# A change to a kernel

A Trainium2 kernel in raw Bass. Each change is traced through the code before it is run; then its result is given, and at the end why.

## The inputs

From the reference program:

~~~python
kernel_name = 'mk_vit_tower_d1_tok_img256_r4_5ad12a'
~~~

The reference program's inputs, by name, type and shape:

~~~text
x: float32 [2, 64, 64, 64]
L0_tok_bases: float32 [64, 3]
L0_tok_W_spline: float32 [64, 192]
L0_tok_b_spline: float32 [64]
L0_tok_W_base: float32 [64, 64]
L0_tok_b_base: float32 [64]
L0_attn_g: float32 []
L0_attn_W_uv: float32 [64, 384]
L0_attn_b_uv: float32 [384]
L0_attn_gamma: float32 [2, 128]
L0_attn_beta: float32 [2, 128]
L0_attn_W_o: float32 [128, 64]
L0_attn_b_o: float32 [64]
L0_ffn_ln1_w: float32 [64]
L0_ffn_ln2_w: float32 [64]
L0_ffn_wq: float32 [64, 64]
L0_ffn_wk: float32 [32, 64]
L0_ffn_wv: float32 [32, 64]
L0_ffn_wo: float32 [64, 64]
L0_ffn_router_w: float32 [8, 64]
L0_ffn_w1: float32 [8, 170, 64]
L0_ffn_w2: float32 [8, 64, 170]
L0_ffn_w3: float32 [8, 170, 64]
~~~

## The kernel

This version passes the check below. Parts that the changes do not touch are left out, as marked.

~~~python
from contextlib import ExitStack
import numpy as np
import concourse.bass as bass
from concourse import mybir
F32 = mybir.dt.float32
F32R = mybir.dt.float32r
BF16 = mybir.dt.bfloat16
ALU = mybir.AluOpType
ACT = mybir.ActivationFunctionType
AX = mybir.AxisListType
P = 128
BATCH, SEQ, C = 2, 4096, 64
TILES = BATCH * SEQ // P
BT = SEQ // P
CH = 512
CT = CH // P
CHUNKS = SEQ // CH
GH = 128
NH, NKV, HD = 4, 2, 16
QKV = (NH + 2 * NKV) * HD
ROPED = (NH + NKV) * HD
Q_PARTS = (0, 0, 1, 0, 2, 1)
K_PARTS = (0, 1, 0, 2, 0, 1)
STACK = len(Q_PARTS) * HD
SHIFT = 3
VW = 32
NE, TOPK, EHID = 8, 2, 170
HIDDEN = NE * EHID
HM = -(-HIDDEN // P)
LN_EPS, RMS_EPS, NORM_EPS = 1e-5, 1e-6, 1e-5
def bcast(ap, axis, n):
    a = ap.unsqueeze(axis)
    shape = list(a.shape)
    shape[axis] = n
    return a.broadcast_to(shape)
class Chain:
    def __init__(self, eng, sem):
        self.eng, self.sem, self.n, self.base = eng, sem, 0, None
    def then(self, ins):
        ins.then_inc(self.sem, 1)
        self.n += 1
    def ready(self):
        self.eng.wait_ge(self.sem, self.n if self.base is None else self.base + self.n)
    def enter(self, base):
        self.outer, self.base, self.n = self.n, base, 0
    def leave(self, per, times):
        assert self.n == per, self.n
        self.base, self.n = None, self.outer + per * times
# ... lines 49 to 51 left out
    def sb(self, name, shape, dt=F32):
        return self.ctx.enter_context(self.nc.sbuf_tensor(f"{self.tag}.{name}", shape, dt))
# ... lines 54 to 57 left out
def token_embedding(nc, d, H, XC, scale):
# ... lines 59 to 61 left out
    with ExitStack() as ctx:
# ... lines 63 to 76 left out
        inv = m.sb("inv", [P, TILES])
# ... lines 78 to 188 left out
def gated_attention(nc, d, H, XC, scale, ident):
    PAIRS = BT // 2
    with ExitStack() as ctx:
# ... lines 192 to 216 left out
        pS = m.ps("pS", [P, 4, 512])
        pO = m.ps("pO", [P, 512])
# ... lines 219 to 222 left out
        pair_made = m.sem("pair_made")
        xT_ready = m.sem("xT_ready")
        xT_made = m.sem("xT_made")
# ... lines 226 to 245 left out
        def _(sp):
            for half in (0, C):
                sp.dma_start(wraw[half:half + C, :], d["W_uv"]).then_inc(weights_in, 16)
# ... lines 249 to 253 left out
        def _(pe):
            pe.wait_ge(weights_in, 96)
            pe.wait_ge(split_done, 1)
            with pe.Fori(0, BATCH) as b:
                with pe.Fori(0, CHUNKS) as c:
                    n = b * CHUNKS + c
                    pe.wait_ge(pair_made, n + 1)
                    for t in range(CT):
                        last = pe.transpose(pT[:, t * P:(t + 1) * P], pair[:, t, :], ident[:])
                    last.then_inc(xT_ready, 1)
                    pe.wait_ge(xT_made, n + 1)
# ... lines 265 to 311 left out
        def _(act):
# ... lines 313 to 315 left out
            with act.Fori(0, BATCH) as b:
                with act.Fori(0, CHUNKS) as c:
# ... lines 318 to 323 left out
                    act.activation(uT[:, bass.ds(c * CH, CH)], pU, ACT.Silu, bias=bcol[:, 0:1]).then_inc(uv_made, 1)
                    act.wait_ge(vb_made, n + 2)
                    act.activation(V[:, bass.ds(c * CT, CT), :], vb[:], ACT.Silu).then_inc(uv_made, 1)
# ... lines 327 to 334 left out
        def _(pool):
# ... lines 336 to 339 left out
            pool.tensor_tensor(H[:], H[:], bcast(bo[:], 1, TILES), ALU.add).then_inc(bo_added, 1)
            with pool.Fori(0, BATCH) as b:
                with pool.Fori(0, CHUNKS) as c:
# ... lines 343 to 350 left out
                    pool.tensor_tensor(klo[:, bass.ds(c * CH, CH)], k[:], hi.bitcast(F32),
                                       ALU.subtract).then_inc(k_made, 1)
                    chain.leave(2, 0)
        @block.vector
        def _(dve):
            chain = Chain(dve, dve_chain)
            for credit, many in ((vb_made, 1), (q_made, 1), (relu_made, 2), (gated_made, 1), (h_made, 1)):
                dve.sem_inc(credit, many)
# ... lines 359 to 363 left out
            with dve.Fori(0, BATCH) as b:
                with dve.Fori(0, CHUNKS) as c:
                    n = b * CHUNKS + c
                    chain.enter(n * 4 + 2)
                    tiles = bass.ds(b * BT + c * CT, CT)
# ... lines 369 to 372 left out
                    dve.tensor_tensor(pair[:, :, C:2 * C], xn[:], pair[:, :, 0:C],
                                      ALU.subtract).then_inc(pair_made, 1)
                    dve.wait_ge(xT_ready, n + 1)
                    dve.tensor_copy(xT[:], pT).then_inc(xT_made, 1)
                    dve.wait_ge(proj_ready, 3 * n + 3)
                    dve.wait_ge(uv_made, 2 * n + 1)
                    dve.tensor_tensor(vb[:], pV.rearrange("p (t c) -> p t c", c=GH), bcast(bv[:], 1, CT),
                                      ALU.add).then_inc(vb_made, 1)
# ... lines 381 to 386 left out
                    dve.tensor_tensor(qlo[:, bass.ds(c * CH, CH)], q[:], hi.bitcast(F32),
                                      ALU.subtract).then_inc(q_made, 1)
                    chain.leave(4, 0)
                with dve.Fori(0, CHUNKS) as qb:
# ... lines 391 to 399 left out
                    dve.scalar_tensor_tensor(out=gated[:], in0=pO[:], scalar=1.0 / GH,
                                             in1=uT[:, bass.ds(qb * CH, CH)], op0=ALU.mult,
                                             op1=ALU.mult).then_inc(gated_made, 1)
                    dve.wait_ge(y_ready, n + 1)
                    tiles = bass.ds(b * BT + qb * CT, CT)
                    dve.tensor_tensor(H[:, tiles, :], pY[:, 0:CT * C].rearrange("p (t c) -> p t c", c=C),
                                      H[:, tiles, :], ALU.add).then_inc(h_made, 1)
def normed_input(nc, H, XC, X2, inv_rms):
    with ExitStack() as ctx:
# ... lines 409 to 415 left out
        inv = m.sb("inv", [P, TILES])
# ... lines 417 to 427 left out
        def _(dve):
# ... lines 429 to 431 left out
            dve.tensor_scalar(shifted[:], var[:], LN_EPS, None, ALU.add).then_inc(shifted_made, 1)
            dve.wait_ge(root_made, 1)
            chain.then(dve.reciprocal(inv[:], root[:]))
            chain.ready()
            chain.then(dve.tensor_tensor(X2[:], XC[:], bcast(inv[:], 2, C), ALU.mult))
            chain.then(dve.tensor_tensor(ms[:], var[:], inv[:], ALU.mult))
            chain.ready()
            chain.then(dve.tensor_tensor(ms[:], ms[:], inv[:], ALU.mult))
            chain.ready()
            dve.tensor_scalar(shifted[:], ms[:], RMS_EPS, None, ALU.add).then_inc(shifted_made, 1)
            dve.wait_ge(root_made, 2)
# ... lines 443 to 448 stand in the diff
    with ExitStack() as ctx:
        m = Scope(nc, ctx, "ca")
        wraw = m.sb("wraw", [P, QKV])
        whi = m.sb("whi", [P, QKV], F32R)
        wlo = m.sb("wlo", [P, QKV], F32R)
        woraw = m.sb("woraw", [P, C])
        wohi = m.sb("wohi", [P, C], F32R)
        wolo = m.sb("wolo", [P, C], F32R)
        ln1 = m.sb("ln1", [P, 1])
        cos = m.sb("cos", [P, BT, HD])
        sin = m.sb("sin", [P, BT, HD])
        hx = m.sb("hx", [P, CT, C])
        pair = m.sb("pair", [P, CT, 2 * C])
        xT = m.sb("xT", [P, CH], F32R)
        direct = m.sb("direct", [P, CT, NH + NKV, HD])
        turned = m.sb("turned", [P, CT, NH + NKV, HD])
        QK = m.sb("QK", [P, BT, ROPED])
        KS = m.sb("KS", [P, CT, NKV, STACK], BF16)
# ... lines 467 to 473 stand in the diff
        probs = m.sb("probs", [P, 2, NH, CH])
        peaks = m.sb("peaks", [P, CT, NH, CHUNKS])
        peak = m.sb("peak", [P, CT, NH])
        left = m.sb("left", [P, CT, NH])
        shift = m.sb("shift", [P, CT, NH, SHIFT + 1], BF16)
        oT = m.sb("oT", [P, CH])
        inv = m.sb("inv", [P, CT, NH])
        y = m.sb("y", [P, CT, C])
        ypair = m.sb("ypair", [P, CT, 2 * C])
        yT = m.sb("yT", [P, CH], F32R)
        pS = m.ps("pS", [P, 2, 512])
        pM = m.ps("pM", [P, 4, 512])
        pO = m.ps("pO", [P, 512])
        pX = m.ps("pX", [P, 512])
        pK, pT, pQ = pM[:, 0, :].bitcast(BF16), pM[:, 2, :], pM[:, 3, :]
# ... lines 489 to 491 left out
        pair_made = m.sem("pair_made")
        xT_ready = m.sem("xT_ready")
        xT_made = m.sem("xT_made")
        qkv_ready = m.sem("qkv_ready")
        roped = m.sem("roped")
        v_made = m.sem("v_made")
        ks_made = m.sem("ks_made")
        kT_ready = m.sem("kT_ready")
        kT_made = m.sem("kT_made")
        qs_made = m.sem("qs_made")
        qT_ready = m.sem("qT_ready")
        qT_made = m.sem("qT_made")
        raw_ready = m.sem("raw_ready")
        raw_free = m.sem("raw_free")
        shift_made = m.sem("shift_made")
        shiftT_ready = m.sem("shiftT_ready")
        shiftT_made = m.sem("shiftT_made")
        vs_made = m.sem("vs_made")
        scores_ready = m.sem("scores_ready")
        probs_made = m.sem("probs_made")
        weighed = m.sem("weighed")
        o_copied = m.sem("o_copied")
        oT_ready = m.sem("oT_ready")
        y_made = m.sem("y_made")
        yT_ready = m.sem("yT_ready")
        yT_made = m.sem("yT_made")
        wo_ready = m.sem("wo_ready")
        x3_made = m.sem("x3_made")
# ... lines 520 to 524 left out
        def _(sp):
            for half in (0, C):
                sp.dma_start(wraw[half:half + C, :], d["wqkv"]).then_inc(weights_in, 16)
                sp.dma_start(woraw[half:half + C, :], d["wo"]).then_inc(weights_in, 16)
                sp.dma_start(ln1[half:half + C, :], d["ln1_w"]).then_inc(weights_in, 16)
            sp.dma_start(cos[:], d["cos"]).then_inc(weights_in, 16)
            sp.dma_start(sin[:], d["sin"]).then_inc(weights_in, 16)
        @block.tensor
        def _(pe):
# ... lines 534 to 675 stand in the diff
                s0 = b * FULL
                with act.Fori(0, CHUNKS) as c:
                    n = b * CHUNKS + c
                    gated_wait(roped, n + 1)
# ... lines 680 to 724 stand in the diff
            def gated_wait(sem, value):
                pool.wait_ge(sem, value)
                pool.sem_inc(pool_gate, 1)
            def chained():
                chain.ready()
                if chain.base is not None:
                    pool.sem_inc(pool_gate, 1)
            def stack(src, out, res, parts, signal):
                def block_of(i):
                    return out[:, :, :, i * HD:(i + 1) * HD]
                first = [parts.index(k) for k in range(3)]
                chain.then(pool.tensor_copy(block_of(first[0]), src))
                chained()
                chain.then(pool.tensor_tensor(res, src, block_of(first[0]), ALU.subtract))
                chained()
                chain.then(pool.tensor_copy(block_of(first[1]), res))
                chained()
                chain.then(pool.tensor_tensor(res, res, block_of(first[1]), ALU.subtract))
                chained()
                chain.then(pool.tensor_copy(block_of(first[2]), res))
                for i, k in enumerate(parts):
                    if i not in first:
                        chain.then(pool.tensor_copy(block_of(i), block_of(first[k])))
                chained()
                pool.sem_inc(signal, 1)
            pool.memset(VA[:], 0.0).then_inc(fills_done, 1)
            pool.wait_ge(fills_done, 1)
            pool.memset(KT[STACK:STACK + SHIFT, :, :], 1.0).then_inc(fills_done, 1)
# ... lines 753 to 758 stand in the diff
                with pool.Fori(0, CHUNKS) as c:
# ... lines 760 to 795 stand in the diff
            chain.then(dve.tensor_scalar(wraw[:], wraw[:], ln1[:, 0:1], None, ALU.mult))
            chain.ready()
            split_weights(dve, chain, wraw[:], whi[:], wlo[:])
            split_weights(dve, chain, woraw[:], wohi[:], wolo[:])
            chain.ready()
            dve.sem_inc(split_done, 1)
            SPLITS = chain.n
            PREP = 6
            TAIL = 11
            def gated_wait(sem, value):
                dve.wait_ge(sem, value)
                dve.sem_inc(dve_gate, 1)
            def chained():
                chain.ready()
                dve.sem_inc(dve_gate, 1)
# ... lines 811 to 830 stand in the diff
                    half = HD // 2
                    for lo, hi in ((0, half), (half, 0)):
                        chain.then(dve.tensor_tensor(turned[:, :, :, lo:lo + half], qk[:, :, :, hi:hi + half],
                                                     bcast(sin[:, own, lo:lo + half], 2, NH + NKV), ALU.mult))
                    chained()
                    chain.then(dve.tensor_tensor(QK[:, own, :].rearrange("p t (h e) -> p t h e", e=HD),
# ... lines 837 to 845 stand in the diff
                        gated_wait(raw_ready, 2 * unit + (k + 1))
                        dve.tensor_reduce(peaks[:, t, 2 * k:2 * k + 2, at].rearrange("p h c -> p (h c)"),
                                          pM[:, 2 * k:2 * k + 2, 0:keys], AX.X, ALU.max).then_inc(raw_free, 1)
                def make_shift(qb):
                    gated_wait(raw_free, 2 * (s0 + before(qb + 1)) + 2)
                    chain.then(dve.tensor_reduce(peak[:], peaks[:, :, :, 0:qb + 1], AX.X, ALU.max, negate=True))
                    chained()
                    chain.then(dve.tensor_copy(shift[:, :, :, 0], peak[:]))
                    chained()
                    chain.then(dve.tensor_tensor(left[:], peak[:], shift[:, :, :, 0], ALU.subtract))
                    chained()
                    chain.then(dve.tensor_copy(shift[:, :, :, 1], left[:]))
                    chained()
                    chain.then(dve.tensor_tensor(left[:], left[:], shift[:, :, :, 1], ALU.subtract))
                    chained()
# ... lines 861 to 911 stand in the diff
        square = m.sb("square", [P, TILES, C])
        ms = m.sb("ms", [P, TILES])
        root = m.sb("root", [P, TILES])
        inv = m.sb("inv", [P, TILES])
        rraw = m.sb("rraw", [P, NE])
        rhi = m.sb("rhi", [P, NE], F32R)
# ... lines 918 to 921 left out
        xT = m.sb("xT", [P, CH], F32R)
# ... lines 923 to 936 left out
        pair_made = m.sem("pair_made")
        xT_ready = m.sem("xT_ready")
        xT_made = m.sem("xT_made")
# ... lines 940 to 949 left out
        def _(sp):
            for half in (0, C):
                sp.dma_start(rraw[half:half + C, :], d["router"]).then_inc(weights_in, 16)
                sp.dma_start(ln2[half:half + C, :], d["ln2_w"]).then_inc(weights_in, 16)
            sp.dma_start(earlier[:], d["earlier"]).then_inc(weights_in, 16)
        @block.scalar
        def _(act):
# ... lines 957 to 959 left out
            act.activation(prob[:], prob[:], ACT.Exp).then_inc(exp_made, 1)
        @block.tensor
        def _(pe):
            pe.wait_ge(split_done, 1)
            with pe.Fori(0, N) as n:
                pe.wait_ge(pair_made, n + 1)
                for t in range(CT):
                    last = pe.transpose(pT[:, t * P:(t + 1) * P], pair[:, t, :], ident[:])
                last.then_inc(xT_ready, 1)
                pe.wait_ge(xT_made, n + 1)
# ... lines 970 to 976 left out
        def _(pool):
            pool.sem_inc(fT_made, 1)
            with pool.Fori(0, N) as n:
                pool.wait_ge(xT_made, n + 1)
                pool.sem_inc(pool_gate, 1)
                pool.tensor_copy(fT[:, bass.ds(n * CH, CH)], xT[:].bitcast(F32)).then_inc(fT_made, 1)
        @block.vector
        def _(dve):
# ... lines 985 to 996 left out
            dve.tensor_scalar(ms[:], ms[:], 1.0 / C, RMS_EPS, ALU.mult, ALU.add).then_inc(ms_made, 1)
# ... lines 998 to 1000 left out
            before = chain.n
            with dve.Fori(0, N) as n:
                chain.enter(n * 2 + before)
                tiles = bass.ds(n * CT, CT)
# ... lines 1005 to 1008 left out
                dve.tensor_tensor(pair[:, :, C:2 * C], flat[:], pair[:, :, 0:C], ALU.subtract).then_inc(pair_made, 1)
                dve.wait_ge(xT_ready, n + 1)
                dve.wait_ge(fT_made, n + 1)
                dve.sem_inc(dve_gate, 1)
                dve.tensor_copy(xT[:], pT[:]).then_inc(xT_made, 1)
# ... lines 1014 to 1021 left out
            dve.tensor_tensor(prob[:], logits[:], bcast(top[:], 2, NE), ALU.subtract).then_inc(margin_made, 1)
# ... lines 1023 to 1052 left out
def hidden_blocks():
    out = []
    for m in range(HM):
        rows = min(P, HIDDEN - m * P)
        out.append((rows, m * P // EHID, (m * P + rows - 1) // EHID + 1))
    return out
def experts(nc, d, H, X3, fT, weight, out):
# ... lines 1060 to 1062 left out
    with ExitStack() as ctx:
# ... lines 1064 to 1097 left out
        def _(sp):
            for half in (0, C):
                sp.dma_start(raw[half:half + C, :], d["w1"]).then_inc(raw_in[0], 16)
                sp.dma_start(ln2[half:half + C, :], d["ln2_w"]).then_inc(raw_in[0], 16)
            sp.dma_start(w2[:], d["w2"]).then_inc(weights_in, 16)
            sp.wait_ge(first_split, 1)
            for half in (0, C):
                sp.dma_start(raw[half:half + C, :], d["w3"]).then_inc(raw_in[1], 16)
            rows = out.rearrange("b (t p) c -> p (b t) c", p=P)
            with sp.Fori(0, N) as n:
                sp.wait_ge(out_made, n + 1)
                sp.sem_inc(sp_gate, 1)
                sp.dma_start(rows[:, bass.ds(n * CT, CT), :], H[:, bass.ds(n * CT, CT), :]).then_inc(stored, 16)
            sp.wait_ge(stored, 16 * N)
        @block.gpsimd
        def _(pool):
            pool.tensor_tensor(H[:], H[:], X3[:], ALU.add).then_inc(x3_added, 1)
        @block.tensor
        def _(pe):
            def gated_wait(sem, value):
                pe.wait_ge(sem, value)
                pe.sem_inc(pe_gate, 1)
# ... lines 1120 to 1122 left out
            with pe.Fori(0, N) as n:
                rhs = fT[:, bass.ds(n * CH, CH)]
                def project(k):
                    rows = blocks[k][0]
                    cols = slice(k * P, k * P + rows)
                    gated_wait(act1_made, n * HM + (k + 1))
                    for w in (w1hi, w1lo):
                        last = pe.matmul(pA[0:rows, k % 2, :], w[:, cols], rhs, start=w is w1hi, stop=w is w1lo)
                    last.then_inc(a_ready, 1)
                    gated_wait(hidden_made, n * HM + (k + 1))
                    for w in (w3hi, w3lo):
                        last = pe.matmul(pB[0:rows, k % 2, :], w[:, cols], rhs, start=w is w3hi, stop=w is w3lo)
                    last.then_inc(b_ready, 1)
                def reduce(k):
                    rows, e0, e1 = blocks[k]
# ... lines 1138 to 1154 left out
        def _(act):
            act.sem_inc(act1_made, 2)
            with act.Fori(0, N) as n:
                for k in range(HM):
                    rows = blocks[k][0]
                    act.wait_ge(a_ready, n * HM + (k + 1))
                    act.wait_ge(hidden_made, n * HM + (k + 1))
                    act.activation(act1[0:rows, k % 2, :], pA[0:rows, k % 2, :], ACT.Silu).then_inc(act1_made, 1)
        @block.vector
        def _(dve):
# ... lines 1165 to 1175 left out
            before = chain.n
            with dve.Fori(0, N) as n:
                chain.enter(n * CT + before)
                for k in range(HM):
                    rows = blocks[k][0]
# ... lines 1181 to 1185 left out
                    dve.tensor_tensor(hidden[0:rows, k, :], pB[0:rows, k % 2, :], act1[0:rows, k % 2, :],
                                      ALU.mult).then_inc(hidden_made, 1)
                for t in range(CT):
# ... lines 1189 to 1191 left out
                    dve.tensor_tensor(scaled[:, t % 2, :, :], pY[:, t, :].rearrange("p (e c) -> p e c", c=C),
                                      by_expert, ALU.mult).then_inc(y_scaled, 1)
# ... lines 1194 to 1198 left out
                tiles = bass.ds(n * CT, CT)
# ... lines 1200 to 1202 left out
def program(nc, d, out):
    with ExitStack() as ctx:
# ... lines 1205 to 1209 left out
        identb = m.sb("identb", [P, P], BF16)
        rawmasks = m.sb("rawmasks", [P, 2, P])
        masks = m.sb("masks", [P, 2, P], BF16)
# ... lines 1213 to 1233 left out
def down_blocks(w2):
    rows = np.ascontiguousarray(w2.transpose(0, 2, 1)).reshape(HIDDEN, C)
# ... lines 1236 to 1243 left out
def shape_constants():
# ... lines 1245 to 1249 left out
    row, col = np.arange(P)[:, None], np.arange(P)[None, :]
    masks = np.stack([np.where(row > col, np.float32(-1e30), np.float32(0)),
# ... lines 1252 to 1292 left out
~~~

## The check

Each version is built for the chip and then run in the instruction-level simulator with its race detector on. The run must end, and the outputs must be finite and agree with the reference within bounds. A version can fail by a data race, a semaphore race, a deadlock, NaN or inf, wrong values, a read of memory that it has not written, or a refusal by the build. The simulator fills memory that was never written with NaN and refuses most reads of bytes that still belong to an earlier tile.

## Change 1, to the kernel above

~~~diff
--- before.py
+++ after.py
@@ -443,6 +443,7 @@
             chain.then(dve.reciprocal(inv_rms[:], root[:]))
             chain.ready()
 def causal_attention(nc, d, X2, inv_rms, ident, identb, masks):
+    LASTQ = CHUNKS - 1
     FULL = CHUNKS * (CHUNKS + 1) // 2 * CT
     def before(qb):
         return 2 * qb * (qb + 1)
@@ -467,7 +468,7 @@
         QS = m.sb("QS", [P, 2, CT, NH, STACK], BF16)
         rest = m.sb("rest", [P, CT, NH, HD])
         KT = m.sb("KT", [STACK + SHIFT, NKV, SEQ], BF16)
-        QT = m.sb("QT", [STACK + SHIFT, 2, NH, CH], BF16)
+        QT = m.sb("QT", [STACK + SHIFT, 3, NH, CH], BF16)
         VA = m.sb("VA", [P, BT, NKV, VW])
         VS = m.sb("VS", [P, CT, NKV, VW])
         zeros = m.sb("zeros", [P, CH], BF16)
@@ -534,142 +535,185 @@
             def gated_wait(sem, value):
                 pe.wait_ge(sem, value)
                 pe.sem_inc(pe_gate, 1)
-            pe.sem_inc(qT_ready, 2)
+            pe.sem_inc(qT_ready, 4)
             pe.sem_inc(weighed, CT)
+            pe.sem_inc(xT_ready, 1)
+            pe.sem_inc(qkv_ready, 1)
             pe.wait_ge(weights_in, 128)
             pe.wait_ge(split_done, 1)
             pe.wait_ge(fills_done, 3)
             with pe.Fori(0, BATCH) as b:
                 s0 = b * FULL
-                with pe.Fori(0, CHUNKS) as c:
-                    n = b * CHUNKS + c
-                    pe.wait_ge(pair_made, n + 1)
+                def turn_rows(n):
+                    gated_wait(pair_made, n + 1)
+                    gated_wait(xT_made, n + 1)
                     for t in range(CT):
                         last = pe.transpose(pT[:, t * P:(t + 1) * P], pair[:, t, :], ident[:])
                     last.then_inc(xT_ready, 1)
-                    pe.wait_ge(xT_made, n + 1)
-                    pe.wait_ge(v_made, n + 1)
+                def project(n):
+                    gated_wait(xT_made, n + 2)
+                    gated_wait(v_made, n + 1)
                     for t in range(CT):
                         for w in (whi, wlo):
                             last = pe.matmul(pQ[:, t * QKV:(t + 1) * QKV], xT[:, t * P:(t + 1) * P], w[:],
                                              start=w is whi, stop=w is wlo)
                     last.then_inc(qkv_ready, 1)
-                    pe.wait_ge(ks_made, n + 1)
-                    pe.wait_ge(kT_made, n + 1)
+                def turn_keys(n):
+                    gated_wait(ks_made, n + 1)
+                    gated_wait(kT_made, n + 1)
                     for kv in range(NKV):
                         for t in range(CT):
                             col = (kv * CT + t) * P
                             last = pe.transpose(pK[0:STACK, col:col + P], KS[:, t, kv, :], identb[:])
                     last.then_inc(kT_ready, 1)
+                n0 = b * CHUNKS
+                turn_rows(n0)
+                project(n0)
+                with pe.Fori(1, CHUNKS) as c:
+                    turn_rows(n0 + c)
+                    project(n0 + c)
+                    turn_keys(n0 + c - 1)
+                turn_keys(n0 + LASTQ)
                 gated_wait(kT_made, (b + 1) * CHUNKS + 1)
                 gated_wait(v_made, (b + 1) * CHUNKS + 1)
-                def turn_queries(qb):
+                def turn_queries(qb, half):
                     n = b * CHUNKS + qb
                     gated_wait(qs_made, n + 1)
-                    gated_wait(raw_free, 2 * (s0 + before(qb)) + 2)
-                    bank = pM[:].bitcast(BF16)
-                    for h in range(NH):
+                    gated_wait(qT_made, 2 * n + half + 1)
+                    bank = pX[:].bitcast(BF16)
+                    for h in range(2):
                         for t in range(CT):
-                            col = ((h % 2) * CT + t) * P
-                            last = pe.transpose(bank[0:STACK, h // 2, col:col + P], QS[:, qb % 2, t, h, :], identb[:])
+                            col = (h * CT + t) * P
+                            last = pe.transpose(bank[0:STACK, col:col + P], QS[:, qb % 2, t, 2 * half + h, :],
+                                                identb[:])
                     last.then_inc(qT_ready, 1)
-                    gated_wait(qT_made, n + 1)
-                def raw_scores(qb, c, t, diag=False):
-                    unit = s0 + before(qb) + 4 * c + t
+                def turn_shift(qb, half):
+                    n = b * CHUNKS + qb
+                    gated_wait(shift_made, n + 1)
+                    gated_wait(shiftT_made, 2 * n + half + 1)
+                    bank = pX[:].bitcast(BF16)
+                    for h in range(2):
+                        for t in range(CT):
+                            col = (h * CT + t) * P
+                            last = pe.transpose(bank[STACK:STACK + SHIFT, col:col + P],
+                                                shift[:, t, 2 * half + h, 0:SHIFT], identb[:])
+                    last.then_inc(shiftT_ready, 1)
+                def raw_scores(qb, order, c, t, diag=False):
+                    unit = s0 + before(qb) + order
                     keys = (t + 1) * P if diag else CH
-                    at = c * CH if diag or isinstance(c, int) else None
                     for k in range(2):
                         gated_wait(raw_free, 2 * unit + (k + 1))
                         for h in (2 * k, 2 * k + 1):
-                            rhs = KT[0:STACK, h // 2, at:at + keys] if at is not None else \
+                            rhs = KT[0:STACK, h // 2, c * CH:c * CH + keys] if isinstance(c, int) else \
                                 KT[0:STACK, h // 2, bass.ds(c * CH, CH)]
-                            last = pe.matmul(pM[:, h, 0:keys], QT[0:STACK, qb % 2, h, t * P:(t + 1) * P], rhs,
+                            last = pe.matmul(pM[:, h, 0:keys], QT[0:STACK, qb % 3, h, t * P:(t + 1) * P], rhs,
                                              start=True, stop=not diag)
                             if diag:
                                 last = pe.matmul(pM[:, h, t * P:keys], identb[:], masks[:, 1, :],
                                                  start=False, stop=True)
                         last.then_inc(raw_ready, 1)
-                def scores(qb, c, t, heads, diag=False):
-                    step = s0 + before(qb) + 4 * c + t
+                def scores(qb, order, c, t, heads, diag=False):
+                    step = s0 + before(qb) + order
                     q0 = t * P if diag else 0
-                    static = diag or isinstance(c, int)
                     for h in heads:
-                        gated_wait(probs_made, 4 * step + (h + 1))
-                        lhsT = KT[:, h // 2, (4 * c + t) * P:(4 * c + t + 1) * P] if static else \
+                        gated_wait(probs_made, 4 * step + (h - 1 if qb == LASTQ else h + 1))
+                        out = pM[:, h, :] if qb == LASTQ else pS[:, h % 2, :]
+                        lhsT = KT[:, h // 2, (4 * c + t) * P:(4 * c + t + 1) * P] if isinstance(c, int) else \
                             KT[:, h // 2, bass.ds(c * CH + t * P, P)]
-                        last = pe.matmul(pS[:, h % 2, q0:CH], lhsT, QT[:, qb % 2, h, q0:CH],
-                                         start=True, stop=not diag)
+                        last = pe.matmul(out[:, q0:CH], lhsT, QT[:, qb % 3, h, q0:CH], start=True, stop=not diag)
                         if diag:
-                            last = pe.matmul(pS[:, h % 2, q0:q0 + P], identb[:], masks[:, 0, :],
-                                             start=False, stop=True)
+                            last = pe.matmul(out[:, q0:q0 + P], identb[:], masks[:, 0, :], start=False, stop=True)
                         last.then_inc(scores_ready, 1)
-                def weigh(qb, c, t, diag=False):
-                    step = s0 + before(qb) + 4 * c + t
-                    q0 = t * P if diag else 0
+                def weigh(qb, order, slot, q0=0):
+                    step = s0 + before(qb) + order
                     gated_wait(vs_made, step + 1)
                     gated_wait(probs_made, 4 * step + 6)
                     for h in range(NH):
-                        last = pe.matmul(pO[VW * h:VW * h + VW, q0:CH], VS[:, t, h // 2, :],
-                                         probs[:, t % 2, h, q0:CH], start=False, stop=False,
+                        last = pe.matmul(pO[VW * h:VW * h + VW, q0:CH], VS[:, slot, h // 2, :],
+                                         probs[:, slot % 2, h, q0:CH], start=False, stop=False,
                                          skip_group_check=True)
                     last.then_inc(weighed, 1)
-                turn_queries(0)
-                for t in range(CT):
-                    raw_scores(0, 0, t, diag=True)
-                for qb in range(CHUNKS):
-                    n = b * CHUNKS + qb
-                    ahead = qb + 1 < CHUNKS
-                    if qb == 0:
-                        turn_shift(pe, gated_wait, pM, shift, identb, shift_made, shiftT_ready, n)
-                    gated_wait(shiftT_made, n + 1)
-                    if ahead:
-                        turn_queries(qb + 1)
-                    gated_wait(o_copied, n + 1)
-                    pe.matmul(pO[:], zeros[:, 0:P], zeros[:], start=True, stop=False, skip_group_check=True)
-                    if qb:
-                        with pe.Fori(0, qb) as c:
-                            for t in range(CT):
-                                scores(qb, c, t, (0, 1))
-                                if t:
-                                    weigh(qb, c, t - 1)
-                                scores(qb, c, t, (2, 3))
-                                if ahead:
-                                    raw_scores(qb + 1, c, t)
-                            weigh(qb, c, CT - 1)
-                    for t in range(CT):
-                        scores(qb, qb, t, (0, 1), diag=True)
-                        if t:
-                            weigh(qb, qb, t - 1, diag=True)
-                        scores(qb, qb, t, (2, 3), diag=True)
-                        if ahead:
-                            raw_scores(qb + 1, qb, t)
-                    weigh(qb, qb, CT - 1, diag=True)
-                    if ahead:
-                        for t in range(CT):
-                            raw_scores(qb + 1, qb + 1, t, diag=True)
-                    gated_wait(o_copied, n + 2)
-                    gated_wait(x3_made, n + 1)
+                def turn_output(qb):
+                    gated_wait(o_copied, b * CHUNKS + qb + 2)
                     for t in range(CT):
                         last = pe.transpose(pX[:, t * P:(t + 1) * P], oT[:, t * P:(t + 1) * P], ident[:])
                     last.then_inc(oT_ready, 1)
-                    if ahead:
-                        turn_shift(pe, gated_wait, pM, shift, identb, shift_made, shiftT_ready, n + 1)
-                    gated_wait(y_made, n + 1)
+                def turn_y(qb):
+                    gated_wait(y_made, b * CHUNKS + qb + 1)
                     for t in range(CT):
                         last = pe.transpose(pX[:, t * P:(t + 1) * P], ypair[:, t, :], ident[:])
                     last.then_inc(yT_ready, 1)
-                    gated_wait(yT_made, n + 1)
+                def project_y(qb):
+                    gated_wait(yT_made, b * CHUNKS + qb + 1)
                     for t in range(CT):
                         for w in (wohi, wolo):
                             last = pe.matmul(pX[:, t * C:(t + 1) * C], yT[:, t * P:(t + 1) * P], w[:],
                                              start=w is wohi, stop=w is wolo)
                     last.then_inc(wo_ready, 1)
+                for qb in (0, 1):
+                    for half in range(2):
+                        turn_queries(qb, half)
+                gated_wait(qT_made, 2 * (b * CHUNKS) + 5)
+                for t in range(CT):
+                    raw_scores(0, t, 0, t, diag=True)
+                for qb in range(CHUNKS):
+                    n = b * CHUNKS + qb
+                    ahead = qb + 1 < CHUNKS
+                    side = [(raw_scores, (qb + 1, t, qb + 1, t, True)) for t in range(CT)] + \
+                        [(raw_scores, (qb + 1, CT + t, qb, t)) for t in range(CT)] if ahead else []
+                    def maxima_work(units):
+                        for f, args in side[:units]:
+                            f(*args)
+                        del side[:units]
+                    if not ahead:
+                        gated_wait(raw_free, 2 * (s0 + FULL) + 2)
+                    maxima_work(1)
+                    gated_wait(x3_made, n + (qb == 0))
+                    turn_shift(qb, 0)
+                    maxima_work(1)
+                    turn_shift(qb, 1)
+                    maxima_work(1)
+                    gated_wait(shiftT_made, 2 * n + 3)
+                    gated_wait(o_copied, n + 1)
+                    pe.matmul(pO[:], zeros[:, 0:P], zeros[:], start=True, stop=False, skip_group_check=True)
+                    for o in range(CT):
+                        t = CT - 1 - o
+                        scores(qb, o, qb, t, (0, 1), diag=True)
+                        if o:
+                            weigh(qb, o - 1, o - 1, (t + 1) * P)
+                        scores(qb, o, qb, t, (2, 3), diag=True)
+                        maxima_work(2 if o else 1)
+                        if qb and o == 0:
+                            turn_output(qb - 1)
+                        if qb and o == 1:
+                            turn_y(qb - 1)
+                        if qb and o == 2:
+                            project_y(qb - 1)
+                        if qb + 2 < CHUNKS and o >= 2:
+                            if o == 2:
+                                gated_wait(x3_made, n + 1)
+                            turn_queries(qb + 2, o - 2)
+                    if qb:
+                        with pe.Fori(0, qb) as c:
+                            for t in range(CT):
+                                order = 4 * c + CT + t
+                                scores(qb, order, c, t, (0, 1))
+                                weigh(qb, order - 1, (t - 1) % CT)
+                                scores(qb, order, c, t, (2, 3))
+                                if ahead:
+                                    raw_scores(qb + 1, order + CT, c, t)
+                    weigh(qb, CT * (qb + 1) - 1, CT - 1)
+                turn_output(LASTQ)
+                turn_y(LASTQ)
+                project_y(LASTQ)
+                gated_wait(x3_made, (b + 1) * CHUNKS + 1)
         @block.scalar
         def _(act):
             def gated_wait(sem, value):
                 act.wait_ge(sem, value)
                 act.sem_inc(act_gate, 1)
-            for credit, many in ((v_made, 1), (kT_made, 1), (probs_made, 2), (o_copied, 1)):
+            for credit, many in ((v_made, 1), (kT_made, 1), (qT_made, 1), (shiftT_made, 1), (probs_made, 2),
+                                 (o_copied, 1)):
                 act.sem_inc(credit, many)
             act.wait_ge(fills_done, 3)
             with act.Fori(0, BATCH) as b:
@@ -680,45 +724,44 @@
                     act.activation(VA[:, bass.ds(c * CT, CT), :, 0:HD],
                                    pQ.rearrange("p (t n) -> p t n", n=QKV)[:, :, ROPED:QKV]
                                    .rearrange("p t (k e) -> p t k e", e=HD), ACT.Copy).then_inc(v_made, 1)
-                    gated_wait(kT_ready, n + 1)
+                    gated_wait(kT_ready, n + 2)
                     act.activation(KT[0:STACK, :, bass.ds(c * CH, CH)],
                                    pK[0:STACK, :].rearrange("p (k n) -> p k n", n=CH),
                                    ACT.Copy).then_inc(kT_made, 1)
-                def take_queries(qb):
-                    gated_wait(qT_ready, b * CHUNKS + qb + 3)
-                    act.activation(QT[0:STACK, qb % 2, :, :].rearrange("p h n -> p (h n)"),
-                                   pM[0:STACK, 0:2, :].bitcast(BF16).rearrange("p a n -> p (a n)"),
-                                   ACT.Copy).then_inc(qT_made, 1)
-                def take_shift(qb):
-                    gated_wait(shiftT_ready, b * CHUNKS + qb + 1)
-                    act.activation(QT[STACK:STACK + SHIFT, qb % 2, :, :].rearrange("p h n -> p (h n)"),
-                                   pM[STACK:STACK + SHIFT, 0:2, :].bitcast(BF16).rearrange("p a n -> p (a n)"),
-                                   ACT.Copy).then_inc(shiftT_made, 1)
-                def exps(qb, c, t, diag=False):
-                    step = s0 + before(qb) + 4 * c + t
-                    q0 = t * P if diag else 0
+                def take(ready, value, made, rows, qb, half):
+                    gated_wait(ready, value)
+                    act.activation(QT[rows, qb % 3, 2 * half:2 * half + 2, :].rearrange("p h n -> p (h n)"),
+                                   pX[rows, :].bitcast(BF16), ACT.Copy).then_inc(made, 1)
+                def take_queries(qb, half):
+                    take(qT_ready, 2 * (b * CHUNKS + qb) + half + 5, qT_made, slice(0, STACK), qb, half)
+                def take_shift(qb, half):
+                    take(shiftT_ready, 2 * (b * CHUNKS + qb) + half + 1, shiftT_made,
+                         slice(STACK, STACK + SHIFT), qb, half)
+                def exps(qb, order, slot, q0=0):
+                    step = s0 + before(qb) + order
                     gated_wait(weighed, step + (CT - 1))
                     for h in range(NH):
                         act.wait_ge(scores_ready, 4 * step + (h + 1))
-                        act.activation(probs[:, t % 2, h, q0:CH], pS[:, h % 2, q0:CH], ACT.Exp,
+                        src = pM[:, h, :] if qb == LASTQ else pS[:, h % 2, :]
+                        act.activation(probs[:, slot % 2, h, q0:CH], src[:, q0:CH], ACT.Exp,
                                        scale=float(HD) ** -0.5).then_inc(probs_made, 1)
-                take_queries(0)
+                for qb in (0, 1):
+                    for half in range(2):
+                        take_queries(qb, half)
                 for qb in range(CHUNKS):
-                    if qb == 0:
-                        take_shift(0)
-                    if qb + 1 < CHUNKS:
-                        take_queries(qb + 1)
+                    for half in range(2):
+                        take_shift(qb, half)
+                    for o in range(CT):
+                        exps(qb, o, o, (CT - 1 - o) * P)
+                        if qb + 2 < CHUNKS and o >= 2:
+                            take_queries(qb + 2, o - 2)
                     if qb:
                         with act.Fori(0, qb) as c:
                             for t in range(CT):
-                                exps(qb, c, t)
-                    for t in range(CT):
-                        exps(qb, qb, t, diag=True)
+                                exps(qb, 4 * c + CT + t, t)
                     gated_wait(weighed, s0 + before(qb + 1) + CT)
                     gated_wait(oT_ready, b * CHUNKS + qb + 1)
                     act.activation(oT[:], pO[:], ACT.Copy).then_inc(o_copied, 1)
-                    if qb + 1 < CHUNKS:
-                        take_shift(qb + 1)
         @block.gpsimd
         def _(pool):
             chain = Chain(pool, pool_chain)
@@ -753,6 +796,7 @@
             pool.wait_ge(fills_done, 2)
             pool.memset(VA[:, :, :, HD:HD + 1], 1.0).then_inc(fills_done, 1)
             pool.sem_inc(oT_ready, 1)
+            pool.sem_inc(kT_ready, 1)
             PER = 8
             with pool.Fori(0, BATCH) as b:
                 s0 = b * FULL
@@ -760,36 +804,38 @@
                     chain.enter(b * (2 * CHUNKS * PER) + c * PER)
                     n = b * CHUNKS + c
                     gated_wait(roped, n + 1)
+                    gated_wait(kT_ready, n + 1)
                     stack(QK[:, bass.ds(c * CT, CT), NH * HD:ROPED].rearrange("p t (h e) -> p t h e", e=HD),
                           KS[:], rest[:, :, 0:NKV, :], K_PARTS, ks_made)
                     chain.leave(PER, 0)
                 def stack_queries(qb):
                     chain.enter(b * (2 * CHUNKS * PER) + (CHUNKS + qb) * PER)
-                    gated_wait(qT_ready, b * CHUNKS + qb + 1)
+                    gated_wait(qT_ready, 2 * (b * CHUNKS + qb) + 2)
                     stack(QK[:, qb * CT:(qb + 1) * CT, 0:NH * HD].rearrange("p t (h e) -> p t h e", e=HD),
                           QS[:, qb % 2, :, :, :], rest[:], Q_PARTS, qs_made)
                     chain.leave(PER, 0)
-                def stage_values(qb, c, t):
-                    gated_wait(weighed, s0 + before(qb) + 4 * c + t + 1)
-                    tile = 4 * c + t if isinstance(c, int) else None
-                    src = VA[:, tile, :, :] if tile is not None else VA[:, bass.ds(c * CT + t, 1), :, :]
-                    dst = VS[:, t, :, :] if tile is not None else VS[:, t:t + 1, :, :]
-                    pool.tensor_copy(dst, src).then_inc(vs_made, 1)
-                stack_queries(0)
-                stack_queries(1)
+                def stage_values(qb, order, c, t, slot):
+                    gated_wait(weighed, s0 + before(qb) + order + 1)
+                    if isinstance(c, int):
+                        pool.tensor_copy(VS[:, slot, :, :], VA[:, 4 * c + t, :, :]).then_inc(vs_made, 1)
+                    else:
+                        pool.tensor_copy(VS[:, slot:slot + 1, :, :],
+                                         VA[:, bass.ds(c * CT + t, 1), :, :]).then_inc(vs_made, 1)
+                for qb in range(3):
+                    stack_queries(qb)
                 for qb in range(CHUNKS):
+                    for o in range(CT):
+                        stage_values(qb, o, qb, CT - 1 - o, o)
                     if qb:
                         with pool.Fori(0, qb) as c:
                             for t in range(CT):
-                                stage_values(qb, c, t)
-                    if qb + 2 < CHUNKS:
-                        stack_queries(qb + 2)
-                    for t in range(CT):
-                        stage_values(qb, qb, t)
+                                stage_values(qb, 4 * c + CT + t, c, t, t)
+                    if qb + 3 < CHUNKS:
+                        stack_queries(qb + 3)
         @block.vector
         def _(dve):
             chain = Chain(dve, dve_chain)
-            for credit, many in ((raw_free, 2), (x3_made, 1)):
+            for credit, many in ((raw_free, 2), (x3_made, 1), (xT_made, 1)):
                 dve.sem_inc(credit, many)
             dve.memset(zeros[:], 0.0)
             dve.wait_ge(weights_in, 128)
@@ -811,20 +857,22 @@
             with dve.Fori(0, BATCH) as b:
                 s0 = b * FULL
                 c0 = b * (CHUNKS * (PREP + TAIL)) + SPLITS
-                with dve.Fori(0, CHUNKS) as c:
-                    n = b * CHUNKS + c
-                    chain.enter(c0 + c * PREP)
+                def split(c):
                     tiles = bass.ds(b * BT + c * CT, CT)
-                    own = bass.ds(c * CT, CT)
                     chain.then(dve.tensor_tensor(hx[:], X2[:, tiles, :], bcast(inv_rms[:, tiles], 2, C), ALU.mult))
                     chained()
+                    gated_wait(xT_ready, b * CHUNKS + c + 1)
                     chain.then(dve.tensor_copy(pair[:, :, 0:C].bitcast(F32R), hx[:]))
                     chained()
                     dve.tensor_tensor(pair[:, :, C:2 * C], hx[:], pair[:, :, 0:C],
                                       ALU.subtract).then_inc(pair_made, 1)
-                    gated_wait(xT_ready, n + 1)
+                def take_rows(c):
+                    gated_wait(xT_ready, b * CHUNKS + c + 2)
+                    gated_wait(qkv_ready, b * CHUNKS + c + 1)
                     dve.tensor_copy(xT[:], pT).then_inc(xT_made, 1)
-                    gated_wait(qkv_ready, n + 1)
+                def rope(c):
+                    own = bass.ds(c * CT, CT) if not isinstance(c, int) else slice(c * CT, (c + 1) * CT)
+                    gated_wait(qkv_ready, b * CHUNKS + c + 2)
                     qk = pQ.rearrange("p (t n) -> p t n", n=QKV)[:, :, 0:ROPED].rearrange(
                         "p t (h e) -> p t h e", e=HD)
                     chain.then(dve.tensor_tensor(direct[:], qk, bcast(cos[:, own, :], 2, NH + NKV), ALU.mult))
@@ -837,9 +885,21 @@
                                                  direct[:], turned[:], ALU.add))
                     chained()
                     dve.sem_inc(roped, 1)
+                chain.enter(c0)
+                split(0)
+                chain.leave(2, 0)
+                with dve.Fori(0, LASTQ) as c:
+                    chain.enter(c0 + 2 + c * PREP)
+                    take_rows(c)
+                    split(c + 1)
+                    rope(c)
                     chain.leave(PREP, 0)
-                def maxima(qb, c, t, diag=False):
-                    unit = s0 + before(qb) + 4 * c + t
+                chain.enter(c0 + 2 + LASTQ * PREP)
+                take_rows(LASTQ)
+                rope(LASTQ)
+                chain.leave(4, 0)
+                def maxima(qb, order, c, t, diag=False):
+                    unit = s0 + before(qb) + order
                     keys = (t + 1) * P if diag else CH
                     at = slice(c, c + 1) if isinstance(c, int) else bass.ds(c, 1)
                     for k in range(2):
@@ -861,51 +921,60 @@
                     chain.then(dve.tensor_copy(shift[:, :, :, 2], left[:]))
                     chained()
                     dve.sem_inc(shift_made, 1)
+                def normalise(qb):
+                    gated_wait(oT_ready, b * CHUNKS + qb + 2)
+                    o = pX[:].rearrange("p (t h e) -> p t h e", h=NH, e=VW)
+                    chain.then(dve.reciprocal(inv[:], o[:, :, :, HD]))
+                    chained()
+                    chain.then(dve.tensor_tensor(y[:].rearrange("p t (h e) -> p t h e", e=HD), o[:, :, :, 0:HD],
+                                                 bcast(inv[:], 3, HD), ALU.mult))
+                    chained()
+                    chain.then(dve.tensor_copy(ypair[:, :, 0:C].bitcast(F32R), y[:]))
+                    chained()
+                    chain.then(dve.tensor_tensor(ypair[:, :, C:2 * C], y[:], ypair[:, :, 0:C], ALU.subtract))
+                    chained()
+                    dve.sem_inc(y_made, 1)
+                def take_y(qb):
+                    gated_wait(yT_ready, b * CHUNKS + qb + 1)
+                    dve.tensor_copy(yT[:], pX[:]).then_inc(yT_made, 1)
+                def add_y(qb):
+                    gated_wait(wo_ready, b * CHUNKS + qb + 1)
+                    tiles = bass.ds(b * BT + qb * CT, CT)
+                    chain.then(dve.tensor_tensor(X2[:, tiles, :], pX[:, 0:CT * C].rearrange("p (t c) -> p t c", c=C),
+                                                 X2[:, tiles, :], ALU.add))
+                    chained()
+                    dve.sem_inc(x3_made, 1)
                 chain.enter(c0 + CHUNKS * PREP)
                 for t in range(CT):
-                    maxima(0, 0, t, diag=True)
+                    maxima(0, t, 0, t, diag=True)
                 make_shift(0)
                 for qb in range(CHUNKS):
-                    n = b * CHUNKS + qb
-                    if qb + 1 < CHUNKS:
+                    ahead = qb + 1 < CHUNKS
+                    if ahead:
+                        for t in range(CT):
+                            maxima(qb + 1, t, qb + 1, t, diag=True)
+                    if qb:
+                        normalise(qb - 1)
+                    if ahead:
+                        for t in range(2):
+                            maxima(qb + 1, CT + t, qb, t)
+                    if qb:
+                        take_y(qb - 1)
+                    if ahead:
+                        for t in range(2, CT):
+                            maxima(qb + 1, CT + t, qb, t)
+                    if qb:
+                        add_y(qb - 1)
+                    if ahead:
                         if qb:
                             with dve.Fori(0, qb) as c:
                                 for t in range(CT):
-                                    maxima(qb + 1, c, t)
-                        for t in range(CT):
-                            maxima(qb + 1, qb, t)
-                        for t in range(CT):
-                            maxima(qb + 1, qb + 1, t, diag=True)
+                                    maxima(qb + 1, 4 * c + (2 * CT + t), c, t)
                         make_shift(qb + 1)
-                    gated_wait(oT_ready, n + 2)
-                    o = pX[:].rearrange("p (t h e) -> p t h e", h=NH, e=VW)
-                    chain.then(dve.reciprocal(inv[:], o[:, :, :, HD]))
-                    chained()
-                    chain.then(dve.tensor_tensor(y[:].rearrange("p t (h e) -> p t h e", e=HD), o[:, :, :, 0:HD],
-                                                 bcast(inv[:], 3, HD), ALU.mult))
-                    chained()
-                    chain.then(dve.tensor_copy(ypair[:, :, 0:C].bitcast(F32R), y[:]))
-                    chained()
-                    chain.then(dve.tensor_tensor(ypair[:, :, C:2 * C], y[:], ypair[:, :, 0:C], ALU.subtract))
-                    chained()
-                    dve.sem_inc(y_made, 1)
-                    gated_wait(yT_ready, n + 1)
-                    dve.tensor_copy(yT[:], pX[:]).then_inc(yT_made, 1)
-                    gated_wait(wo_ready, n + 1)
-                    tiles = bass.ds(b * BT + qb * CT, CT)
-                    chain.then(dve.tensor_tensor(X2[:, tiles, :], pX[:, 0:CT * C].rearrange("p (t c) -> p t c", c=C),
-                                                 X2[:, tiles, :], ALU.add))
-                    chained()
-                    dve.sem_inc(x3_made, 1)
+                normalise(LASTQ)
+                take_y(LASTQ)
+                add_y(LASTQ)
                 chain.leave(CHUNKS * TAIL, 0)
-def turn_shift(pe, gated_wait, pM, shift, identb, shift_made, shiftT_ready, n):
-    gated_wait(shift_made, n + 1)
-    bank = pM[:].bitcast(BF16)
-    for h in range(NH):
-        for t in range(CT):
-            col = ((h % 2) * CT + t) * P
-            last = pe.transpose(bank[STACK:STACK + SHIFT, h // 2, col:col + P], shift[:, t, h, 0:SHIFT], identb[:])
-    last.then_inc(shiftT_ready, 1)
 def routing(nc, d, X3, ident, fT, weight):
     with ExitStack() as ctx:
         m = Scope(nc, ctx, "ro")
~~~

### Trace

1. The diff in order.
 - `LASTQ = 7` is added, and `QT` grows from 2 to 3 slots of [99, 4, 512] bf16.
 - PE: credits `qT_ready` 4, `xT_ready` 1, `qkv_ready` 1. Preparation is split into `turn_rows`, `project`, `turn_keys`. Query and shift transposes go in halves through `pX`. The diagonal comes first, output work is deferred one block, and `LASTQ` scores go to `pM`.
 - ACT: credits `qT_made` 1, `shiftT_made` 1. `take_queries` and `take_shift` go by halves from `pX` into `QT[.., qb % 3, ..]`.
 - Pool: credit `kT_ready` 1, three stacks ahead, staging in the new order.
 - DVE: credit `xT_made` 1, `split`/`take_rows`/`rope` pipelined, `normalise`/`take_y`/`add_y` deferred. `turn_shift` moves inside.

2. Preparation, n=0, 1 and 7. `turn_rows(n)` waits `xT_made` n+1, meaning n copies out of `pT`, and leaves `xT_ready` at n+2, which `take_rows` awaits. That copy also waits `qkv_ready` n+1, so n projections have finished reading `xT`. `project` waits `xT_made` n+2 and `v_made` n+1; ACT reads `pQ` only after `roped`, so both readers of `pQ` are covered. `split(c+1)` rewrites `hx` after `take_rows(c)` saw `xT_ready` c+2, which follows `pair_made` c+1. Closed.

3. Can the delayed keys block? ACT posts `v_made` for chunk c before it waits `kT_ready` n+2. PE needs only that `v_made` for `project(c+1)`, then issues `turn_keys(c)`. Pool rewrites `KS` at `kT_ready` n+1, which with its credit means n key transposes. The last chunk has `turn_keys(n0 + LASTQ)`, after the loop. No cycle.

4. Chain counts: `split` 2, `rope` 4 (direct, two turned, add), giving `PREP` 6. 2 + 7·6 + 4 = 48 = 8·6. The tail is 6 for the shift, 4 for `normalise` and 1 for `add_y`, giving 11. These agree.

5. Query halves, with i = 2n+half. PE waits `qT_made` i+1, which with the credit is i takes, so every earlier half has left `pX`. It then brings `qT_ready` to i+5, the value `take_queries` awaits. Pool's wait of 2n+2 means 2n−2 halves turned, so query n−2 has left its `QS` slot. The `pX` and `QS` side is consistent.

6. `QT` reuse: query qb+2 lands in slot (qb−1)%3. The take follows PE transposes issued after all matmuls of block qb−1, and the Trainium skill's TensorE page states that MATMULs start and complete in program order. The overwrite is safe.

7. `QT` read after write: who waits for the second half before `raw_scores` reads it? The old `turn_queries` ended with `gated_wait(qT_made, n + 1)`; the new one has no closing wait. For queries 0 and 1, `gated_wait(qT_made, 2 * (b * CHUNKS) + 5)` covers four takes. Query 2 is turned in block 0 at o=2 and o=3. Its second half has i=5 and waits `qT_made` 6, meaning takes 0..4; take 5 would make 7.

8. What does PE wait on after those transposes, b=0? Block 0 has no `Fori`. `weigh(0, 3, 3)` waits `vs_made` 4 and `probs_made` 4·3+6 = 18, the last exponential of step 3. On ACT, `exps(qb, o, ...)` precedes `take_queries(qb + 2, o - 2)` at o=3, so 18 is reached before take 5 even starts. Pool posts `vs_made` from `weighed` alone.

9. Block 1 then opens with `maxima_work(1)`, which is `raw_scores(2, 0, 2, 0, True)`. Unit 12 waits only `raw_free` 25 and 26. For k=1 it reads `QT[0:STACK, 2, h, 0:128]` for h=2,3. Could `raw_free` carry the order indirectly? DVE posts it from `raw_ready`, which comes from PE. Up to that point its block-0 work is `maxima(1, ..)` and `make_shift(1)`; neither awaits an ACT result produced after take 5. `o_copied`, which would imply take 5, is first awaited later, after the shifts. So the ACT write of `QT[0:96, 2, 2:4, :]` and this PE read have no ordering path. On b=0 no earlier write of `QT` covers those bytes either.

10. Do later blocks share it? Block 1 turns query 3, then runs `Fori(0, 1)`, whose exponentials follow take_queries(3, 1) on ACT. The Trainium skill's PSUM page calls the ScalarE queue strict FIFO, and PE awaits those `probs_made` counts before block 2. The hole is confined to query 2, in each batch.

11. `pX` in block 1: `turn_shift(1, 0)` waits `x3_made` 1 (the credit) and `shiftT_made` 3, neither of which implies take 5. It writes partitions 96..98 while the take reads 0..95. These are different quadrants, which the Trainium skill's PSUM page measures as free of collision, so this overlap alone is harmless.

12. Deferred output at qb≥1 with work ahead: PE has issued 4 raw units before `turn_output`, 6 before `turn_y`, 8 before `project_y`. DVE places `normalise` after 4, `take_y` after 6 and `add_y` after 8. Unit 5 needs the maximum of unit 4, behind `normalise`, whose transpose is already issued. The `x3_made` n+1 wait at o=2 comes after `project_y`. No deadlock.

13. `LASTQ`: `scores` waits 4·step+h−1, meaning 4(step−1)+h+1 exponentials, so bank h of `pM` was read. The first use follows `raw_free` 2·(s0+144)+2. `probs` alternates by slot parity, and ACT's `weighed` step+3 implies step−2 was weighed. `weigh` receives q0=(t+1)·P of the previous diagonal tile. These hold, and the batch end waits `x3_made` (b+1)·8+1.

14. Weighing: counts, banks and values otherwise line up. The fault met first is the unordered ACT write and PE read of `QT` slot 2, heads 2 and 3, at the start of block 1. The missing order exists on every schedule, even if timing would often deliver the take first. The forecast is that the race detector reports a data race.

Verdict before the run: it fails with a data race (chance of passing: 8 in 100).

### Result

The version failed with a data race.

~~~text
RaceCondition: Single-core race (core 0)
READ(ca.QT) without proper synchronization with prior op WRITE(ca.QT) which is Activation instruction #369, but this READ is only synchronized with Activation instructions through #368.
Prior Instruction I-6305 : ACT Activation out=[dt.bfloat16@ca.QT_set+5120:[[6144, 96], [1, 1024]]] in=[dt.bfloat16@ca.pX_set:[[1024, 96], [1, 1024]], 0, 1, 0] func=ActivationFunctionType.Copy  update:S[ca.qT_made]++1
Current Instruction I-1787 :  PE Matmult out=[dt.float32@ca.pM_set+1024:[[2048, 128], [1, 128]]] in=[dt.bfloat16@ca.KT_set+5120:[[8192, 96], [1, 128]], dt.bfloat16@ca.QT_set+5120:[[6144, 96], [1, 128]]] start_tensor_calc=True stop_tensor_calc=False tile_size=(128, 128) tile_position=(0, 0) 
~~~

## Trying a fix

Steps 7 to 9 found it: Activation #369, I-6305, writes ca.QT at +5120, slot 2, heads 2 and 3; Matmult I-1787 in `raw_scores(2, ...)` reads it while ordered only through #368. PE must await `qT_made` 16b+7 before block 1's first raw unit.

~~~diff
--- before.py
+++ after.py
@@ -668,4 +668,6 @@
                     if not ahead:
                         gated_wait(raw_free, 2 * (s0 + FULL) + 2)
+                    else:
+                        gated_wait(qT_made, 2 * n + 5)
                     maxima_work(1)
                     gated_wait(x3_made, n + (qb == 0))
~~~

With one credit, `2 * n + 5` counts every take through query n+1, both halves, before `maxima_work(1)`. Block 1 of batch 0 awaits 7, which includes take 5; its transposes were issued in block 0, and no later PE event feeds that take, so no deadlock arises. Block 0 repeats a satisfied wait. All takes are ordered on ACT. The remaining risk is a second fault hidden by the first, since the simulation stopped early in block 1. Chance of passing: 85 in 100.

The patched version failed with a data race.

~~~text
PsumBankConflict: PSUM bank conflict (core 0): PE WRITE(ca.pX) and the earlier DVE READ(ca.pX) both use PSUM bank 7, partitions 0-31, and nothing orders them: the earlier instruction is DVE instruction #902 and engine PE is only synchronized with DVE instructions through #901. Two engines may not access one 2048-byte PSUM bank within the same 32-partition quadrant at the same time, reads included and whether or not their bytes overlap (here partitions 0-127 on DVE and 0-127 on PE): the bank is one single-ported RAM per partition and the hardware does not arbitrate. On trn2 the NEFF runs to completion and NRT reports TRAINIUM_NC_ERROR_TYPE_PSUM_COLLISION (NRT_EXEC_COMPLETED_WITH_ERR, code 1004), a colliding read can return corrupted data and a colliding Activation or DVE write is mostly dropped; measured for every pairing of a PE write, an Activation read or write and a DVE read or write in one block, clean across quadrants and across banks. Order the two with a semaphore wait, or put them on different banks. (neuron-cc's scheduler fences such pairs, in a pass concourse does not run; 
~~~

### A second try, on top of the first

The first fault is gone: `ca.QT` is no longer reported, and another fault that it hid shows. The message (cut at its end) sets a PE write of `pX`, bank 7, against DVE read #902, with PE ordered only through #901. In block 7 DVE runs `normalise(6)`, `take_y(6)`, `add_y(6)` with nothing between, so #901 is likely `take_y`, known to PE by `yT_made`, and #902 `add_y`. After `project_y(6)` PE next writes `pX` in `turn_output(LASTQ)`, which waits `o_copied` alone. Earlier blocks await `x3_made` before `turn_shift`; the deferred output after the last block has no such wait. One credit and 8b+7 additions make `(b + 1) * CHUNKS`, so PE must await that count before the transposes.

~~~diff
--- before.py
+++ after.py
@@ -706,4 +706,5 @@
                                     raw_scores(qb + 1, order + CT, c, t)
                     weigh(qb, CT * (qb + 1) - 1, CT - 1)
+                gated_wait(x3_made, (b + 1) * CHUNKS)
                 turn_output(LASTQ)
                 turn_y(LASTQ)
~~~

The wait counts `add_y(6)`, whose `x3_made` increment follows its completed read of `pX`, so `turn_output(LASTQ)` is ordered after it. `add_y(6)` needs only `wo_ready` from `project_y(6)`, issued at o=2 of block 7, so no cycle arises. The next addition needs PE's later transposes, so the count is exact. The other full-width writes to `pX` have their waits. A further hidden fault in batch 1 remains possible. Chance of passing: 88 in 100.

The patched version passed the check.

The first run shows the `QT` race gone; the second, with both waits, passes, so the bank conflict is gone too. This is a cure, though the patched version was not run on a chip. In blocks other than block 1 the `qT_made` wait repeats order that already holds, so `qb == 1` alone would do. The second wait could also stand inside `turn_output`, with the count `b * CHUNKS + qb + 1`. Nothing of the change is given up; that PE cannot start the last transposes before `add_y(6)` is required order.

## Why change 1 failed

A read of what another engine wrote must be ordered after that write, by a wait on it or through other waits; this rule comes from the first message and the code. Before the change, the closing `gated_wait(qT_made, n + 1)` in `turn_queries` supplied that order. The change dropped it, and for the second half of query 2 nothing took its place.

The second rule is that two engines on one PSUM bank and quadrant need order, as the second message says. Before the change, `gated_wait(x3_made, n + 1)` stood before every output transpose. Deferral left it at o=2 under `qb + 2 < CHUNKS`, so it vanishes in the last two blocks. `turn_shift` in block 7 covers additions up to `add_y(5)`, and no wait before `turn_output(LASTQ)` covers the next; the wait at the batch end comes after that write.

The Trainium skill's overview says that engines run in parallel and synchronize only through semaphores. A chip could therefore read unfinished or old queries and take wrong maxima. At the bank it could meet a PSUM collision, in which a read can return wrong data (neither was run).

The trace in hindsight. The forecast was right. Steps 7 to 9 decided it, with the right head pair, counts (6, 18, 25, 26) and matmul.

Step 14, "counts, banks and values otherwise line up", is false, as the first try's run showed. In the `LASTQ` block the last `x3_made` wait PE made before `turn_output(LASTQ)` was for 7 (b=0), the credit plus six adds, and `turn_output(LASTQ)` needs 8. Step 12 covered only blocks with work ahead, and step 13 did not check `pX`.

To carry over. When hand-offs are split into halves or deferred, check that the order each removed closing wait gave still holds, through some wait or chain of waits, for the last half before its first read. Check also that in the last block, where look-ahead work and its guarded waits vanish, each write to a shared PSUM bank is still ordered after the other engines' earlier accesses to the same quadrants.
